# A change to a kernel

A Trainium2 kernel in raw Bass. Each change is traced through the code before it is run; then its result is given, and at the end why.

## The inputs

From the reference program:

~~~python
kernel_name = 'mk_xattn_ffn_d1_seqx_r4_c5d6ed'
~~~

The reference program's inputs, by name, type and shape:

~~~text
x: float32 [4, 512, 256]
ctx_1024: float32 [4, 512, 256]
L0_xattn_wq: float32 [256, 256]
L0_xattn_bq: float32 [256]
L0_xattn_wk: float32 [256, 256]
L0_xattn_bk: float32 [256]
L0_xattn_wv: float32 [256, 256]
L0_xattn_bv: float32 [256]
L0_xattn_wo: float32 [256, 256]
L0_xattn_bo: float32 [256]
L0_ffn_positions: int32 [256]
L0_ffn_theta: float32 [32]
L0_ffn_gamma1: float32 [256]
L0_ffn_gamma2: float32 [256]
L0_ffn_q_w: float32 [256, 1024]
L0_ffn_q_b: float32 [1024]
L0_ffn_k_w: float32 [256, 1024]
L0_ffn_k_b: float32 [1024]
L0_ffn_v_w: float32 [256, 1024]
L0_ffn_v_b: float32 [1024]
L0_ffn_o_w: float32 [1024, 256]
L0_ffn_o_b: float32 [256]
L0_ffn_router_w: float32 [256, 31]
L0_ffn_router_b: float32 [31]
L0_ffn_sh_w1: float32 [256, 256]
L0_ffn_sh_b1: float32 [256]
L0_ffn_sh_w2: float32 [256, 256]
L0_ffn_sh_b2: float32 [256]
L0_ffn_re_w1: float32 [31, 256, 256]
L0_ffn_re_b1: float32 [31, 256]
L0_ffn_re_w2: float32 [31, 256, 256]
L0_ffn_re_b2: float32 [31, 256]
~~~

## The kernel

This version passes the check below. Parts that the changes do not touch are left out, as marked.

~~~python
from contextlib import ExitStack
import numpy as np
import concourse.bass as bass
from concourse import mybir
from concourse.alu_op_type import AluOpType as ALU
F32 = mybir.dt.float32
F32R = mybir.dt.float32r
BF16 = mybir.dt.bfloat16
I32 = mybir.dt.int32
U32 = mybir.dt.uint32
ACT = mybir.ActivationFunctionType
AX = mybir.AxisListType
P = 128
B, S, D = 4, 512, 256
# ... lines 15 to 18 left out
H = 16
D1 = D // H
D2 = 64
W2 = H * D2
QUADS = B * H // 4
# ... lines 24 to 48 left out
    def sb(self, name, shape, dt=F32):
        return self.stack.enter_context(self.nc.sbuf_tensor(f"{self.tag}_{name}", shape, dt))
    def ps(self, name, cols=512):
        return self.stack.enter_context(self.nc.psum_tensor(f"{self.tag}_{name}", [P, cols], F32))
    def sem(self, name):
        self.sems.append(self.nc.alloc_semaphore(f"{self.tag}_{name}"))
        return self.sems[-1]
# ... lines 56 to 78 left out
def project1(nc, c, t):
    a = Alloc(nc, "p1")
    with a.stack:
# ... lines 82 to 112 left out
        def _(sp):
# ... lines 114 to 122 left out
            for u in range(4 * B):
                b, is_q, m = u // 4, u % 4 >= 2, u % 2
                sp.wait_ge(split, u + 1)
                dst = (t["qs1"] if is_q else t["ks1"])[b * H + 8 * m:b * H + 8 * m + 8]
                parts = [(high, 0), (low, D1), (high, 2 * D1)] if is_q else [(high, 0), (high, D1), (low, 2 * D1)]
                for src, row in parts:
                    sp.dma_start(dst[:, row:row + D1, :], src[:, u % 4, :].bitcast(F32)).then_inc(stack_out[u % 4], 16)
# ... lines 130 to 141 left out
        def _(act):
            for dst, name in ((wk, "L0_xattn_wk"), (wv, "L0_xattn_wv"), (wq, "L0_xattn_wq")):
                act.dma_start(dst[:, :, :], t[name].rearrange("(k p) n -> p k n", p=P)).then_inc(w_in, 16)
            for dst, name in ((bq, "L0_xattn_bq"), (bk, "L0_xattn_bk")):
                act.dma_start(dst[:, :], t[name]).then_inc(w_in, 16)
            act.dma_start(bv[:, :], t["L0_xattn_bv"].to_broadcast([P, D])).then_inc(w_in, 16)
            act.wait_ge(w_in, 16 * 6)
            act.activation(bq4[:, :], bq[:, :], ACT.Copy, scale=SCALE).then_inc(bq_scaled, 1)
            def turned_ctx(b):
                for k in range(DC):
                    n = DC * b + k
                    act.wait_ge(c_turned, n + 1)
                    act.activation(cT[:, k, S * b:S * b + S], tb[n % 2][:, :], ACT.Copy).then_inc(c_copied, 1)
            def unit(u):
# ... lines 156 to 161 left out
                act.activation(full[:, u % 4, :], qb[u % 2][:, :], ACT.Identity,
                               bias=(bq4 if is_q else bk)[:, m:m + 1], scale=SCALE if is_q else 1.0).then_inc(qk_full, 1)
# ... lines 164 to 180 left out
            for table, scaled in ((c.sin, c.sin_q), (c.cos, c.cos_q)):
                act.activation(scaled[:, :], table[:, :], ACT.Copy, scale=D2 ** -0.5)
# ... lines 183 to 287 left out
                        dve.tensor_add(vout[:, n % 4, j, :], vb[n % 2][:, D * j:D * j + D], bv[:, :]).then_inc(v_full, 1)
                parts(4 * b)
                parts(4 * b + 1)
                for k in range(DC):
                    n = DC * b + k
                    dve.wait_ge(x_turned, n + 1)
                    dve.tensor_copy(xT[:, k, S * b:S * b + S], tb[2 + n % 2][:, :]).then_inc(x_copied, 1)
                if b + 1 < B:
                    norm(b + 1)
                parts(4 * b + 2)
                parts(4 * b + 3)
def attention(nc, c, t, two):
    a = Alloc(nc, "a2" if two else "a1")
    stacks_q, stacks_k, values_d, out_d, sums_d = (
        t["qs2" if two else "qs1"], t["ks2" if two else "ks1"], t["vs2" if two else "vs1"], t["o2" if two else "o1"],
        t["s2"])
# ... lines 304 to 310 stand in the diff
    KS = D2 if two else SP1
# ... lines 312 to 318 stand in the diff
        km = a.sb("km", [ROWS, SLOTS, S], F32R)
        keep_q = a.sb("keep_q", [P, 1]) if two else None
        zero = None if two else a.sb("zero", [1, S])
        vals = a.sb("vals", [P, 2, SB, 4, D2 if two else 32])
        probs = a.sb("probs", [P, 8, PCOLS])
        junk = a.sb("junk", [P, SB, S], BF16)
        mx = a.sb("mx", [P, 2, SB])
        mxr = a.sb("mxr", [P, 2, SB], F32R)
        ones = a.sb("ones", [P, 32]) if two else None
        part = a.sb("part", [P, 8, S - P]) if two else None
        osb = a.sb("osb", [P, 2, S])
        ssb = a.sb("ssb", [P, 2, S]) if two else None
        sc = [a.ps("sc0"), a.ps("sc1")]
        sc.append(sc[0] if two else a.ps("sc2"))
        mrow = a.ps("mrow")
        st = a.ps("st", 1536)
        ob = a.ps("ob")
        sums = a.ps("sums") if two else None
        loaded = [a.sem(f"loaded{i}") for i in range(8)]
# ... lines 338 to 340 left out
        rows_set, masked, summed, split_dve, split_act = (a.sem(n) for n in ("rows_set", "masked", "summed", "split_dve", "split_act"))
        set_up, scored, reduced, maxed, turned, row_set, st_done, exp_done = (a.sem(n) for n in (
            "set_up", "scored", "reduced", "maxed", "turned", "row_set", "st_done", "exp_done"))
        pv_done, o_copied, s_copied = (a.sem(n) for n in ("pv_done", "o_copied", "s_copied"))
        first_in, inverted = a.sem("first_in"), a.sem("inverted")
        rec = a.sb("rec", [P, EARLY * S * H // P]) if two else None
        block = a.stack.enter_context(nc.Block())
        def ge(eng, sem, it, per_pass, const):
            if not isinstance(it, int):
                assert PEELED * per_pass + const > 0
                eng.wait_ge(sem, per_pass * it + const)
            elif per_pass * it + const > 0:
                eng.wait_ge(sem, per_pass * it + const)
        def steps(eng, step, last, end=PASSES):
            for s in range(8 * PEELED):
                step(s // 8, s % 8)
            with eng.Fori(PEELED, end) as it:
                for r in range(8):
                    step(it, r)
            for s in range(8 * end, last + 1):
                step(s // 8, s % 8)
        def there(it, r):
            return not isinstance(it, int) or 0 <= 8 * it + r < HEADS
        @block.sync
        def _(sp):
# ... lines 366 to 377 stand in the diff
                        sp.dma_start(km[0:SP1, r, :].bitcast(F32), stacks_k[8 * it + r]).then_inc(loaded[r], 16)
                        sp.dma_start(qm[KR:KR + 1, r, :].bitcast(F32), zero[:, :]).then_inc(loaded[r], 16)
            def load_values(it, j):
                ge(sp, pv_done, it, 8, 4 * j - 4)
                src = values_d[2 * it + j].rearrange("(kb p) d -> p kb d", p=P)
                if two:
                    sp.dma_start(vals[:, j % 2, :, :, :].rearrange("p kb h d -> p kb (h d)"), src).then_inc(v_loaded[j % 2], 16)
                else:
                    for kb in range(SB):
                        sp.dma_start(vals[:, j % 2, kb, :, 0:D1], src[:, kb, :].rearrange("p (h d) -> p h d", h=4))\
                          .then_inc(v_loaded[j % 2], 16)
            def load_experts(first, n):
                for k in range(DC):
                    sp.dma_start(c.w1[:, bass.ds(first, n), FF * k:FF * k + FF],
                                 t["L0_ffn_re_w1"][bass.ds(first, n), P * k:P * k + P, :].rearrange("e p n -> p e n"))\
                      .then_inc(c.w1_in, 16)
            def store_quad(it, j):
                for n in range(OUTS * j, OUTS * j + OUTS):
                    ge(sp, o_copied, it, 2 * OUTS, n + 1)
                    sp.dma_start(out_d[2 * OUTS * it + n], osb[:, n % 2, :]).then_inc(stored[n % 2], 16)
                if two:
                    ge(sp, s_copied, it, 2, j + 1)
                    sp.dma_start(sums_d[2 * it + j], ssb[0:P:32, j % 2, :]).then_inc(s_stored[j % 2], 16)
            def next_stage():
                if two:
                    for sl in range(2):
                        sp.wait_ge(s_stored[sl], 16 * EARLY * SB // 2)
                    sums = sums_d[0:EARLY * SB].rearrange("q h n -> (q h n)").rearrange("(p n) -> p n", p=P)
                    sp.dma_start(rec[:, :], sums).then_inc(first_in, 16)
                    sp.dma_start(c.ow[:, :, :], t["L0_ffn_o_w"].rearrange("(k p) n -> p k n", p=P)).then_inc(c.ow_in, 16)
                    return
                for sl in range(2):
                    sp.wait_ge(stored[sl], 16 * SB // 2)
                for m in range(DC):
                    heads = out_d[2 * m:2 * m + 2].rearrange("q h d n -> (q h) d n")
                    sp.dma_start(c.rT[:, 0, m, :], heads[:, D1:D1 + 1, :].to_broadcast([8, D1, S])).then_inc(first_in, 16)
                    sp.dma_start(c.oT[:, 0, m, :], heads[:, 0:D1, :]).then_inc(first_in, 16)
                sp.dma_start(c.wo[:, :, :], t["L0_xattn_wo"].rearrange("(k p) n -> p k n", p=P)).then_inc(c.small_in, 16)
                sp.dma_start(c.bo[:, :], t["L0_xattn_bo"].to_broadcast([P, D])).then_inc(c.small_in, 16)
                sp.dma_start(c.g1[:, :], t["L0_ffn_gamma1"].to_broadcast([P, D])).then_inc(c.small_in, 16)
                sp.dma_start(c.bqk[:, 0, :], t["L0_ffn_q_b"]).then_inc(c.small_in, 16)
                sp.dma_start(c.bqk[:, 1, :], t["L0_ffn_k_b"]).then_inc(c.small_in, 16)
                sp.dma_start(c.bv[:, :], t["L0_ffn_v_b"]).then_inc(c.small_in, 16)
                sp.dma_start(c.x[:, 0, :, :], t["x"][0].rearrange("(s p) d -> p s d", p=P)).then_inc(c.small_in, 16)
            sp.wait_ge(set_up, 4)
            sp.wait_ge(rows_set, 3)
            for n in range(2 * PEELED):
                load_stacks(n // 2, n % 2)
                if n >= 3:
                    store_quad(0, n - 3)
                if n:
                    load_values((n - 1) // 2, (n - 1) % 2)
            if two:
                load_experts(0, E - 4 * (PASSES - PEELED))
                sp.dma_start(c.w1[:, :, DC * FF:], t["L0_ffn_re_b1"]).then_inc(c.w1_in, 16)
            with sp.Fori(PEELED, PASSES) as it:
                for j in range(2):
                    load_stacks(it, j)
                    store_quad(it, j - 3)
                    load_values(it, j - 1)
                    if two:
                        load_experts(4 * it + (E - 4 * PASSES) + 2 * j, 2)
            load_values(PASSES - 1, 1)
            next_stage()
            for n in range(2 * PASSES - 3, 2 * PASSES):
                if two and n == 2 * PASSES - 1:
                    sp.wait_ge(inverted, 1)
                    sp.dma_start(t["r2"][0:EARLY * SB].rearrange("q h n -> (q h n)").rearrange("(p n) -> p n", p=P), rec[:, :])\
                      .then_inc(c.r2_out, 16)
                store_quad(n // 2, n % 2)
            for sl in range(2):
                sp.wait_ge(stored[sl], 16 * PASSES * OUTS)
                if two:
                    sp.wait_ge(s_stored[sl], 16 * PASSES)
        @block.gpsimd
        def _(pool):
            pool.memset(qm[KR if two else 0:ROWS, :, :].bitcast(F32), 0.0).then_inc(set_up, 1)
            pool.wait_ge(set_up, 1)
            if two:
                pool.memset(keep_q[:, :], 0.0).then_inc(set_up, 1)
                pool.memset(ones[:, :], 1.0).then_inc(set_up, 1)
                pool.wait_ge(set_up, 3)
                pool.memset(keep_q[0:D2, :], 1.0).then_inc(set_up, 1)
# ... lines 461 to 465 left out
            def select(cols):
                pool.nop(nofuse=True)
# ... lines 468 to 491 left out
        def _(pe):
            def score(out, sl, qb, n):
                q, k = slice(P * qb, P * qb + P), slice(0, n)
                if two:
                    pe.matmul(out, qa[:, sl, q], ka[:, sl, k], start=True, stop=False)
                return pe.matmul(out, qm[:, sl, q], km[:, sl, k], start=not two, stop=True)
            def shifted(sl, kb, half):
                out = st[:, KCOL[kb]:KCOL[kb] + KLEN[kb]]
                k, q = slice(P * kb, P * kb + P), slice(P * kb, S)
                if two and half == 0:
                    pe.matmul(out, ka[:, sl, k], qa[:, sl, q], start=True, stop=False)
                if half == 1:
                    return pe.matmul(out, km[:, sl, k], qm[:, sl, q], start=not two, stop=True)
            def values(n, j, it, kb):
                for hh in range(2 if two else 4):
                    hq = 2 * (j // 2) + hh if two else hh
                    M = D2 if two else 32
                    mm = pe.matmul(ob[M * hh:M * hh + M, P * kb:S], vals[:, n % 2, kb, hq, :],
                                   probs[:, (4 * n + hq) % 8, KCOL[kb]:KCOL[kb] + KLEN[kb]],
                                   start=(kb == 0), stop=(kb == (2 if two else 3)), tile_position=(0, M * hh))
                return mm
            def step(it, r):
                new, old, mid, late = there(it, r), there(it, r - 2), there(it, r - 1), there(it, r - 6)
# ... lines 515 to 522 stand in the diff
                    score(sc[0][:, :], sl, 3, S).then_inc(scored, 1)
                    if not two:
                        ge(pe, reduced, it, 24, 3 * r - 1)
                        score(sc[2][:, 0:2 * P], sl, 1, 2 * P).then_inc(scored, 1)
                if old:
                    ge(pe, row_set, it, 8, r - 1)
                    ge(pe, exp_done, it, 24, 3 * (h - 1) + 1)
                    shifted(osl, 0, 0)
                    shifted(osl, 0, 1).then_inc(st_done, 1)
                    ge(pe, exp_done, it, 24, 3 * (h - 1) + 2)
                    shifted(osl, 1, 0)
                    shifted(osl, 1, 1)
                    shifted(osl, 3, 0)
                if late:
                    n, j = (r - 6) // 4, (r - 6) % 4
                    if j == 0:
# ... lines 539 to 549 left out
                if not two and old:
                    shifted(osl, 3, 1).then_inc(st_done, 1)
                if late:
                    mm = values(n, j, it, kbs[0])
                if two and old:
                    shifted(osl, 3, 1).then_inc(st_done, 1)
# ... lines 556 to 575 left out
                if new:
                    if two:
                        ge(pe, reduced, it, 24, 3 * r + 1)
                        score(sc[2][:, 0:2 * P], sl, 1, 2 * P).then_inc(scored, 1)
                    ge(pe, reduced, it, 24, 3 * r)
                    score(sc[1][:, 0:3 * P], sl, 2, 3 * P)
                    score(sc[1][:, 3 * P:S], sl, 0, P).then_inc(scored, 1)
                if old:
                    ge(pe, exp_done, it, 24, 3 * h)
                    shifted(osl, 2, 0)
                    shifted(osl, 2, 1).then_inc(st_done, 1)
            pe.wait_ge(set_up, 4)
            pe.wait_ge(rows_set, 3)
            steps(pe, step, HEADS + 5)
        @block.scalar
        def _(act):
# ... lines 592 to 600 stand in the diff
                    h = r - 2
                    ge(act, st_done, it, 24, 3 * h + u + 1)
                    lo, hi = S * u, min(S * u + S, PCOLS)
                    act.activation(probs[:, h % 8, lo:hi], st[:, lo:hi], ACT.Exp).then_inc(exp_done, 1)
                if two and there(it, r + 1):
                    split(it, r + 1)
                if there(it, r - 2):
                    ge(act, pv_done, it, 8, 4 * ((r - 10) // 4) + 4)
                    exps(0)
                if there(it, r - 2):
                    exps(1)
                if there(it, r - 1):
                    h = r - 1
                    ge(act, turned, it, 8, h + 1)
                    act.activation(qm[KR:KR + 1, h % SLOTS, :], mrow[0:1, :], ACT.Copy).then_inc(row_set, 1)
                if there(it, r - 2):
                    exps(2)
                if not two and isinstance(it, int) and it == 1 and r < 3:
                    n = ("L0_ffn_q_w", "L0_ffn_k_w", "L0_ffn_v_w")[r]
                    act.dma_start(c.wqkv[:, r, :, :], t[n].rearrange("(k p) n -> p k n", p=P)).then_inc(c.wqkv_in, 16)
                p = r - 6
                if p % (4 // OUTS) == 4 // OUTS - 1 and there(it, p):
# ... lines 623 to 625 left out
                    act.activation(osb[:, n % 2, :], ob[:, :], ACT.Copy).then_inc(o_copied, 1)
                    if two and n % 2 == 1:
                        n = n // 2
                        ge(act, s_stored[n % 2], it, 16, 16 * (n // 2))
                        act.activation(ssb[:, n % 2, :], sums[:, :], ACT.Copy).then_inc(s_copied, 1)
            act.wait_ge(set_up, 4)
            if two:
                split(0, 0)
            steps(act, step, HEADS + 5, PASSES - 1 if two else PASSES)
        @block.vector
        def _(dve):
            def largest(it, r, src, qb):
                n = P * qb + P
                dve.nop(nofuse=True)
                return dve.tensor_tensor_reduce(
                    out=junk[:, qb, 0:n], in0=src, in1=c.mask_qk[:, S - n:S], scale=1.0, scalar=-3e38,
# ... lines 642 to 656 stand in the diff
                    largest(it, r, sc[0][:, :], 3).then_inc(reduced, 1)
                if two and there(it, r + 1):
                    split(it, r + 1)
                if there(it, r):
                    ge(dve, scored, it, 24, 3 * r + 2)
                    largest(it, r, sc[2][:, 0:2 * P], 1).then_inc(reduced, 1)
                    ge(dve, scored, it, 24, 3 * r + 3)
                    largest(it, r, sc[1][:, 0:3 * P], 2)
                    largest(it, r, sc[1][:, 3 * P:S], 0).then_inc(reduced, 1)
                    ge(dve, reduced, it, 24, 3 * r + 3)
                    ge(dve, turned, it, 8, r - 1)
                    dve.tensor_copy(mxr[:, r % 2, :], mx[:, r % 2, :]).then_inc(maxed, 1)
            dve.memset(km[KR if two else 0:ROWS, :, :].bitcast(F32), 0.0).then_inc(rows_set, 1)
            dve.wait_ge(rows_set, 1)
            dve.memset(km[KR:KR + 1, :, :].bitcast(F32), 1.0).then_inc(rows_set, 2)
            if two:
# ... lines 673 to 682 left out
        self.sem, self.n = sem, 0
# ... lines 684 to 693 left out
    dve.wait_ge(tick.sem, k)
    k = tick.add(dve.tensor_mul(out, out, v))
    dve.wait_ge(tick.sem, k)
    k = tick.add(dve.tensor_scalar(out, out, -0.5, 1.5, ALU.mult, ALU.add))
    dve.wait_ge(tick.sem, k)
    k = tick.add(dve.tensor_mul(out, out, inv))
    dve.wait_ge(tick.sem, k)
def project2(nc, c, t):
    a = Alloc(nc, "p2")
    with a.stack:
        oT, rT, x, wo, bo, g1, bqk, bv = c.oT, c.rT, c.x, c.wo, c.bo, c.g1, c.bqk, c.bv
        srec = a.sb("srec", [(B - 1) * H, S])
        x1, xn = a.sb("x1", [P, 2, SB, D]), a.sb("xn", [P, 2, SB, D])
        sq = a.sb("sq", [P, D])
        stats, mv = a.sb("stats", [P, TILES, 6]), a.sb("mv", [P, TILES, 2])
        r1, r2 = a.sb("r1", [P, 4, TILES]), a.sb("r2", [P, 4, TILES])
# ... lines 710 to 715 stand in the diff
        prod = a.sb("prod", [P, 2, 4, S])
        ROT = 4
        rot = a.sb("rot", [P, ROT, 2, S])
        vout = a.sb("vout", [P, 2, W2])
        op = [a.ps("op0"), a.ps("op1")]
        vb = [a.ps("vb0"), a.ps("vb1")]
        ub = [a.ps(f"ub{i}") for i in range(4)]
        s_in, r_out, small_in = a.sem("s_in"), a.sem("r_out"), c.small_in
        o_in = [a.sem(f"o_in{i}") for i in range(B)]
        x_in = [a.sem(f"x_in{i}") for i in range(B)]
        srec_done, xb_done = a.sem("srec_done"), a.sem("xb_done")
        projected, x1_done, xn_done, root_asked, rooted, squared = (a.sem(n) for n in (
# ... lines 728 to 733 stand in the diff
        v_mul, v_full, tick_s = a.sem("v_mul"), a.sem("v_full"), a.sem("tick")
        u_out = [a.sem(f"u_out{i}") for i in range(ROT)]
        v_out = [a.sem(f"v_out{i}") for i in range(2)]
        r_st = [a.sem(f"resid_out{i}") for i in range(2)]
        block = a.stack.enter_context(nc.Block())
        UNITS = 8
        def flat(x):
            return x.rearrange("p i d -> p (i d)")
        @block.sync
        def _(sp):
            sp.dma_start(srec[:, :], t["o1"][SB:, :, D1, :].rearrange("q h n -> (q h) n")).then_inc(s_in, 16)
            def load(b):
                if b >= 2:
                    sp.wait_ge(projected, SB * (b - 1))
                    sp.wait_ge(x1_done, SB * (b - 1))
                sp.dma_start(x[:, b % 2, :, :], t["x"][b].rearrange("(s p) d -> p s d", p=P)).then_inc(x_in[b], 16)
# ... lines 750 to 753 left out
                        sp.wait_ge(srec_done, 1)
                        sp.dma_start(t["r1"][SB:].rearrange("q h n -> (q h) n"), srec[:, :]).then_inc(r_out, 16)
                        sp.wait_ge(r_out, 16)
                    heads = t["r1"][q:q + 2].rearrange("q h (o n) -> (q h) o n", o=1)
                    sp.dma_start(rT[:, b % 2, m, :], heads.to_broadcast([8, D1, S])).then_inc(o_in[b], 16)
            def store(b):
                sp.wait_ge(xn_done, SB * (b + 1))
                for src, name in ((x1, "x1"), (xn, "xn")):
                    sp.dma_start(t[name][SB * b:SB * b + SB].rearrange("s p d -> p s d"), src[:, b % 2, :, :])\
                      .then_inc(r_st[b % 2], 16)
            load(1)
            store(0)
            for b in range(B):
                if b + 2 < B:
                    load(b + 2)
                for u in range(UNITS * b, UNITS * b + UNITS):
# ... lines 770 to 777 stand in the diff
                    sp.wait_ge(v_full, 2 * (i + 1))
                    sp.dma_start(t["vs2"][SB * b:SB * b + SB, P * (i % SB):P * (i % SB) + P, :].rearrange("g p d -> p g d"),
                                 vout[:, i % 2, :].rearrange("p (g d) -> p g d", g=4)).then_inc(v_out[i % 2], 16)
                if b + 1 < B:
                    store(b + 1)
            for i in range(2):
# ... lines 784 to 790 stand in the diff
                act.activation(wh[i][:, :, :], c.wqkv[:, i, :, :], ACT.Copy).then_inc(split_h, 1)
            def aside(b, n):
                cols = slice(SB * b, SB * b + SB)
                if n == 3:
                    act.wait_ge(root_asked, 2 * b + 1)
                    act.activation(r1[:, 1, cols], r1[:, 0, cols], ACT.Sqrt).then_inc(rooted, 1)
                if n == 4:
                    act.wait_ge(shifted, b + 1)
                    if b >= 2:
                        act.wait_ge(r_st[b % 2], 32 * (b // 2))
                    for i in range(SB):
                        m = SB * b + i
                        act.activation(xn[:, b % 2, i, :], x1[:, b % 2, i, :], ACT.Identity, bias=shift[:, m:m + 1],
                                       scale=r1[:, 3, m:m + 1]).then_inc(xf_done, 1)
                    for i in range(SB):
                        m = SB * b + i
                        act.wait_ge(xf_done, m + 1)
                        if m:
                            act.wait_ge(squared, m)
                        act.activation(sq[:, :], xn[:, b % 2, i, :], ACT.Square, accum_out=ssum[:, m:m + 1]).then_inc(squared, 1)
                if n == 5:
                    act.wait_ge(root_asked, 2 * b + 2)
                    act.activation(r2[:, 1, cols], r2[:, 0, cols], ACT.Sqrt).then_inc(rooted, 1)
            def parts(b):
                for k in range(DC):
                    act.wait_ge(t_done, DC * b + k + 1)
                    act.activation(xh[:, k, b % 2, :], op[k][:, :], ACT.Copy).then_inc(h_copied, 1)
            def value_half(n):
                i, half = n // 2, n % 2
                act.wait_ge(v_mul, n + 1)
# ... lines 821 to 826 stand in the diff
            for n in range(3, 6):
                aside(0, n)
            parts(0)
            for b in range(B):
                for n in range(UNITS):
# ... lines 832 to 839 stand in the diff
                pe.wait_ge(small_in, 16 * 7)
                for i in range(SB):
                    n = SB * b + i
                    bank = op[i // 2]
                    for m in range(DC):
                        pe.wait_ge(c.o_scaled, DC * b + m + 1)
                        if n >= SB and i % 2 == 0 and m == 0:
                            pe.wait_ge(x1_done, n - 2)
                        mm = pe.matmul(bank[:, D * (i % 2):D * (i % 2) + D], oT[:, b % 2, m, P * i:P * i + P],
                                       wo[:, m, :], start=(m == 0), stop=(m == DC - 1))
                    mm.then_inc(projected, 1)
            def turn(b):
                pe.wait_ge(xn_done, SB * (b + 1))
                for k in range(DC):
                    for i in range(SB):
                        mm = pe.transpose(op[k][:, P * i:P * i + P], xn[:, b % 2, i, P * k:P * k + P], c.ident[:, :])
                    mm.then_inc(t_done, 1)
            def unit(u):
                b, g, i = u // UNITS, u % UNITS // 2, u % 2
                if u < 2:
                    pe.wait_ge(split_l, i + 1)
                if u >= 2:
                    pe.wait_ge(prods, 4 * (u - 1))
                for half in range(2):
                    cols = slice(2 * P * g + P * half, 2 * P * g + P * half + P)
                    bank = ub[2 * (u % 2) + half]
# ... lines 866 to 871 left out
            def value_half(n):
                i, half = n // 2, n % 2
                b, cols = i // SB, slice(S * half, S * half + S)
                toks = slice(P * (i % SB), P * (i % SB) + P)
                if n == 0:
                    pe.wait_ge(split_l, 3)
# ... lines 878 to 880 left out
                pe.matmul(vb[half][:, :], ones[:, :], bvp[:, cols], start=True, stop=False)
                for k in range(DC):
                    for xt, wt in ((xh, wh[2]), (xh, wl[2]), (xlo, wh[2])):
                        mm = pe.matmul(vb[half][:, :], xt[:, k, b % 2, toks], wt[:, k, cols], start=False,
# ... lines 885 to 888 left out
            for b in range(B):
                pe.wait_ge(parts_done, DC * (b + 1))
                for n in range(UNITS):
                    unit(UNITS * b + n)
                    if n == UNITS - 1 and b + 1 < B:
                        turn(b + 1)
                    value_half(UNITS * b + n)
                    if n == 1 and b + 1 < B:
                        outputs(b + 1)
        @block.gpsimd
        def _(pool):
            def aside(b, n):
                if n == 0:
                    pool.wait_ge(o_in[b], 16 * 2 * DC)
                    for m in range(DC):
                        pool.tensor_tensor(oT[:, b % 2, m, :], oT[:, b % 2, m, :], rT[:, b % 2, m, :], ALU.mult).then_inc(c.o_scaled, 1)
                if n == 1:
                    if b:
                        pool.wait_ge(x_in[b], 16)
                    else:
                        pool.wait_ge(small_in, 16 * 7)
                    for i in range(SB):
# ... lines 911 to 917 stand in the diff
                        .then_inc(rotated, 1)
            def low_weight(i):
                pool.wait_ge(split_h, i + 1)
                pool.tensor_tensor(wl[i][:, :, :], c.wqkv[:, i, :, :], wh[i][:, :, :].bitcast(F32), ALU.subtract).then_inc(split_l, 1)
            pool.memset(ones[:, :].bitcast(F32), 1.0).then_inc(bias_set, 1)
            pool.wait_ge(bias_set, 1)
            pool.memset(bvp[:, :].bitcast(F32), 0.0).then_inc(bias_set, 1)
            aside(0, 1)
            for i in range(3):
                low_weight(i)
            for b in range(B):
                for n in range(UNITS):
                    unit(UNITS * b + n)
                    if b + 1 < B:
                        aside(b + 1, n)
        @block.vector
        def _(dve):
# ... lines 935 to 965 left out
                    for i in range(SB):
                        m = SB * b + i
                        dve.scalar_tensor_tensor(out=xn[:, b % 2, i, :], in0=xn[:, b % 2, i, :], scalar=r2[:, 3, m:m + 1],
                                                 in1=g1[:, :], op0=ALU.mult, op1=ALU.mult).then_inc(xn_done, 1)
            def parts(b):
                for k in range(DC):
                    dve.wait_ge(h_copied, DC * b + k + 1)
                    dve.tensor_sub(xlo[:, k, b % 2, :], op[k][:, :], xh[:, k, b % 2, :].bitcast(F32)).then_inc(parts_done, 1)
            def unit(u):
                g, is_k = u % UNITS // 2, u % 2
                dve.wait_ge(unit_done, u + 1)
                cos, sin = (c.cos, c.sin) if is_k else (c.cos_q, c.sin_q)
                for n, (half, table) in enumerate(((0, cos), (1, sin), (0, sin), (1, cos))):
                    if u >= 2:
                        dve.wait_ge(rotated, 2 * (u - 2) + n // 2 + 1)
# ... lines 981 to 986 stand in the diff
            dve.wait_ge(bias_set, 3)
            dve.tensor_sub(bvp[32:33, :], bv[:, :], bvp[0:1, :].bitcast(F32)).then_inc(bias_set, 1)
            for n in range(2, 5):
                aside(0, n)
            dve.wait_ge(s_in, 16)
            dve.reciprocal(srec[:, :], srec[:, :]).then_inc(srec_done, 1)
            for n in range(5, 7):
                aside(0, n)
            parts(0)
            for b in range(B):
                for n in range(UNITS):
                    if n == UNITS - 1 and b + 1 < B:
                        parts(b + 1)
# ... lines 1000 to 1007 stand in the diff
        CH = W2 // P
        RING = 5
        srec = a.sb("srec", [P, (B - EARLY) * H * S // P])
        oT, rT = a.sb("oT", [P, RING, S]), a.sb("rT", [P, RING, S])
        ow = c.ow
        ob, g2, sb2 = (a.sb(n, [P, D]) for n in ("ob", "g2", "sb2"))
        rb, sb1 = a.sb("rb", [P, E]), a.sb("sb1", [P, FF // P])
        rw = a.sb("rw", [P, DC, E])
        sw1, sw2 = a.sb("sw1", [P, DC, FF]), a.sb("sw2", [P, FF // P, D])
        ao, an = a.sb("ao", [P, 2, SB, D]), a.sb("an", [P, 2, SB, D])
        ssum, r2 = a.sb("ssum", [P, TILES]), a.sb("r2", [P, 4, TILES])
        anT = a.sb("anT", [P, DC, S])
        hid = a.sb("hid", [P, FF // P, S])
        op, tp, hp, yp = ([a.ps(f"{n}{i}") for i in range(2)] for n in ("op", "tp", "hp", "yp"))
        s_in, srec_done, r_out, small_in = (a.sem(n) for n in ("s_in", "srec_done", "r_out", "small_in"))
# ... lines 1023 to 1037 left out
        def _(sp):
# ... lines 1039 to 1042 left out
            def batch(b):
                for g in range(CH * b, CH * b + CH):
# ... lines 1045 to 1059 left out
                    for h in range(2):
                        sp.dma_start(rT[D2 * h:D2 * h + D2, g % RING, :],
                                     t["r2"][g // 2, 2 * (g % 2) + h:2 * (g % 2) + h + 1, :].to_broadcast([D2, S]))\
# ... lines 1063 to 1073 left out
        def _(act):
            act.wait_ge(o_scaled, 2)
            for dst, name, pat in ((rw, "L0_ffn_router_w", "(k p) n -> p k n"),
                                   (sw1, "L0_ffn_sh_w1", "(k p) n -> p k n"), (sw2, "L0_ffn_sh_w2", "(k p) n -> p k n")):
                act.dma_start(dst[:, :, :], t[name].rearrange(pat, p=P)).then_inc(small_in, 16)
            for dst, name in ((ob, "L0_ffn_o_b"), (g2, "L0_ffn_gamma2"), (sb2, "L0_ffn_sh_b2"), (rb, "L0_ffn_router_b")):
                act.dma_start(dst[:, :], t[name].to_broadcast([P, dst.shape[1]])).then_inc(small_in, 16)
# ... lines 1081 to 1100 left out
            def post(b):
                for k in range(DC):
# ... lines 1103 to 1105 left out
                    act.activation(anT[:, k, :], tp[k][:, :], ACT.Copy).then_inc(t_copied, 1)
# ... lines 1107 to 1180 left out
        def _(pool):
# ... lines 1182 to 1187 left out
            def scale(b):
# ... lines 1189 to 1193 left out
            for b in range(B):
                scale(b)
# ... lines 1196 to 1246 left out
def route(nc, c, t):
    a = Alloc(nc, "rt")
    with a.stack:
# ... lines 1250 to 1331 left out
        def _(dve):
# ... lines 1333 to 1338 left out
            for dst, src in ((e_nof, e_no), (j_nof, j_no), (t_nof, t_no), (row_nof, row_no), (p_nof, p_no)):
                dve.tensor_copy(dst[:, :], src[:, :]).then_inc(numbers, 1)
# ... lines 1341 to 1396 left out
def experts(nc, c, t):
    a = Alloc(nc, "ex")
    with a.stack:
# ... lines 1400 to 1413 left out
        def ge(eng, sem, it, per_pass, const):
            if not isinstance(it, int):
                assert PEELED * per_pass + const > 0
                eng.wait_ge(sem, per_pass * it + const)
            elif per_pass * it + const > 0:
                eng.wait_ge(sem, per_pass * it + const)
# ... lines 1420 to 1431 left out
        def _(pool):
            def step(it, r):
                sl = r % 4
                ge(pool, turned, it, 4, r - 3)
                pool.tensor_copy(idc[:, sl:sl + 1], c.ids[:, bass.ds(4 * it + r, 1)]).then_inc(id_set, 1)
                ge(pool, id_set, it, 4, r + 1)
                pool.nop(nofuse=True)
                pool.indirect_dma_start(out=xg[:, sl, :], out_offset=None, in_=t["an"],
                                        in_offset=bass.IndirectOffsetOnAxis(ap=idc[:, sl:sl + 1], axis=0)).then_inc(gathered[sl], 16)
# ... lines 1441 to 1450 left out
        def _(pe):
            def step(it, r):
                if there(it, r):
                    sl = r % 4
                    ge(pe, gathered[sl], it, 16, 16)
                    ge(pe, x_copied, it, 4, r - 1)
                    for k in range(DC):
                        mm = pe.transpose(tb[r % 2][:, P * k:P * k + P], xg[:, sl, P * k:P * k + P], c.ident[:, :])
# ... lines 1459 to 1481 left out
        def _(act):
            def step(it, r):
# ... lines 1484 to 1491 left out
                if there(it, r - 2):
# ... lines 1493 to 1495 left out
                    act.activation(y[:, n % 4, :], yb[n % 2][:, 0:D], ACT.Copy).then_inc(y_copied, 1)
# ... lines 1497 to 1507 left out
def combine(nc, c, t, out):
    a = Alloc(nc, "cb")
    with a.stack:
# ... lines 1511 to 1546 left out
        def _(act):
            for b in range(B):
                act.wait_ge(g_turned, b + 1)
                act.activation(gateT[:, S * b:S * b + S], gt_b[b % 2][0:E, :], ACT.Copy).then_inc(g_copied, 1)
# ... lines 1551 to 1567 left out
        @block.sync
        def _(sp):
            sp.dma_start(b2[:, :], t["L0_ffn_re_b2"]).then_inc(b2_in, 16)
            for i in range(TILES):
                sp.wait_ge(summed, ADDS * (i + 1))
                sp.dma_start(out[i // SB, P * (i % SB):P * (i % SB) + P, :], c.base[:, i, :]).then_inc(out_s, 16)
            sp.wait_ge(out_s, 16 * TILES)
NAMES = ["x", "ctx_1024", "L0_xattn_wq", "L0_xattn_bq", "L0_xattn_wk", "L0_xattn_bk", "L0_xattn_wv",
         "L0_xattn_bv", "L0_xattn_wo", "L0_xattn_bo", "L0_ffn_theta", "L0_ffn_gamma1", "L0_ffn_gamma2",
         "L0_ffn_q_w", "L0_ffn_q_b", "L0_ffn_k_w", "L0_ffn_k_b", "L0_ffn_v_w", "L0_ffn_v_b", "L0_ffn_o_w",
         "L0_ffn_o_b", "L0_ffn_router_w", "L0_ffn_router_b", "L0_ffn_sh_w1", "L0_ffn_sh_b1", "L0_ffn_sh_w2",
         "L0_ffn_sh_b2", "L0_ffn_re_w1", "L0_ffn_re_b1", "L0_ffn_re_w2", "L0_ffn_re_b2"]
def program(nc, t, out):
    def scratch(name, shape, dt=F32):
        t[name] = nc.dram_tensor(name, shape, dt).ap()
    scratch("qs1", (B * H, SP1, S))
# ... lines 1584 to 1591 stand in the diff
    scratch("r2", (QUADS, 4, S))
    scratch("an", (TOK, D))
    scratch("ye", (P * NT, D))
    scratch("r1", (QUADS, 4, S))
    scratch("x1", (TILES, P, D))
    scratch("xn", (TILES, P, D))
    c = Alloc(nc, "keep")
    c.keep = c
    with c.stack:
        c.w1_loads = 2 * (1 + 2 * (B * H // 8 - 2)) + 1
        c.w1_in, c.w2_in, c.wqkv_in = c.sem("w1_in"), c.sem("w2_in"), c.sem("wqkv_in")
        c.small_in, c.o_scaled, c.r2_out, c.ow_in = (c.sem(n) for n in ("small_in", "o_scaled", "r2_out", "ow_in"))
        make_identities(nc, c)
        rope = Alloc(nc, "rope")
        with rope.stack:
            c.cos, c.sin, c.cos_q, c.sin_q = (rope.sb(n, [P, S]) for n in ("cos", "sin", "cos_q", "sin_q"))
            project1(nc, c, t)
            c.wqkv = rope.sb("wqkv", [P, 3, DC, W2])
# ... lines 1610 to 1630 left out
def kernel(**inputs):
# ... lines 1632 to 1636 left out
    for n in ("L0_ffn_q_w", "L0_ffn_k_w", "L0_ffn_q_b", "L0_ffn_k_b"):
        w = x[n].reshape(-1, 4, 4, D2 // 2, 2)
# ... lines 1639 to 1654 left out
~~~

## The check

Each version is built for the chip and then run in the instruction-level simulator with its race detector on. The run must end, and the outputs must be finite and agree with the reference within bounds. A version can fail by a data race, a semaphore race, a deadlock, NaN or inf, wrong values, a read of memory that it has not written, or a refusal by the build. The simulator fills memory that was never written with NaN and refuses most reads of bytes that still belong to an earlier tile. The race detector takes semaphore waits and drains, with what follows from them, as order. Queue order serves between TensorE's matmuls and transposes, except in the row-tile case below; on another engine it does not order a compute instruction's write after an earlier compute instruction's read, whatever the distance. It also counts as data races, when nothing orders them, two engines on one PSUM bank and 32-partition quadrant, reads included; two matmuls from different row tiles of one tiling mode into one bank and quadrant; and two Pool instructions in which different Q7 cores both read or both write the same 16 partitions, the cores being counted from each operand's start partition. A wait on an engine's compute instruction covers its earlier compute instructions. Most reads of SBUF or PSUM bytes last written under another tensor's name are refused, padding included.

## Change 1, to the kernel above

~~~diff
--- before.py
+++ after.py
@@ -304,7 +304,7 @@
     HEADS = B * H
     PASSES = HEADS // 8
     PEELED = 2
-    NLOAD = 2 if two else 3
+    NLOAD = 3
     NV = 1 if two else SB
     KR = 64
     ROWS = P
@@ -312,7 +312,6 @@
     SLOTS = 4 if two else 8
     OUTS = 2 if two else 1
     with a.stack:
-        raw = a.sb("raw", [P, 4, S]) if two else None
         qa = a.sb("qa", [P, SLOTS, S], F32R) if two else None
         ka = a.sb("ka", [P, SLOTS, S], F32R) if two else None
         qm = a.sb("qm", [ROWS, SLOTS, S], F32R)
@@ -366,12 +365,10 @@
             def load_stacks(it, j):
                 for r in range(4 * j, 4 * j + 4):
                     if two:
-                        ge(sp, split_dve, it, 32, 4 * (r - 3))
-                        sp.nop(nofuse=True)
-                        ge(sp, split_act, it, 16, 2 * (r - 3))
-                        sp.nop(nofuse=True)
-                        sp.dma_start(raw[0:D2, r % 4, :], stacks_q[8 * it + r]).then_inc(loaded[r], 16)
-                        sp.dma_start(raw[D2:P, r % 4, :], stacks_k[8 * it + r]).then_inc(loaded[r], 16)
+                        ge(sp, st_done, it, 24, 3 * (r - SLOTS) + 3)
+                        sp.dma_start(qa[:, r % SLOTS, :].bitcast(F32), stacks_q[8 * it + r]).then_inc(loaded[r], 16)
+                        sp.dma_start(ka[0:D2, r % SLOTS, :].bitcast(F32), stacks_k[8 * it + r][0:D2, :]).then_inc(loaded[r], 16)
+                        sp.dma_start(km[0:D2, r % SLOTS, :].bitcast(F32), stacks_k[8 * it + r][D2:P, :]).then_inc(loaded[r], 16)
                     else:
                         ge(sp, st_done, it, 24, 3 * (r - 8) + 3)
                         sp.dma_start(qm[0:SP1, r, :].bitcast(F32), stacks_q[8 * it + r]).then_inc(loaded[r], 16)
@@ -515,8 +512,9 @@
                 h, sl, osl = r - 2, r % SLOTS, (r - 2) % SLOTS
                 if new:
                     if two:
-                        ge(pe, split_dve, it, 32, 4 * r + 4)
-                        ge(pe, split_act, it, 16, 2 * r + 2)
+                        pe.wait_ge(loaded[r], 16 * NLOAD * (it + 1))
+                        ge(pe, split_dve, it, 8, r + 1)
+                        ge(pe, split_act, it, 8, r + 1)
                     else:
                         pe.wait_ge(loaded[r], 16 * NLOAD * (it + 1))
                     ge(pe, reduced, it, 24, 3 * r - (1 if two else 2))
@@ -592,9 +590,7 @@
             def split(it, r):
                 sl = r % SLOTS
                 act.wait_ge(loaded[r % 8], 16 * NLOAD * (it + r // 8 + 1))
-                ge(act, st_done, it, 24, 3 * (r - 4) + 3)
-                act.activation(ka[0:D2, sl, :], raw[D2:P, r % 4, :], ACT.Copy).then_inc(split_act, 1)
-                act.activation(qm[0:KR + 1, sl, :], raw[0:KR + 1, r % 4, :], ACT.Identity, scale=keep_q[0:KR + 1, 0:1])\
+                act.activation(qm[0:KR + 1, sl, :], qa[0:KR + 1, sl, :].bitcast(F32), ACT.Identity, scale=keep_q[0:KR + 1, 0:1])\
                    .then_inc(split_act, 1)
             def step(it, r):
                 def exps(u):
@@ -642,15 +638,8 @@
                     op0=ALU.add, op1=ALU.max, accum_out=mx[:, r % 2, qb:qb + 1])
             def split(it, r):
                 sl = r % SLOTS
-                q, k = raw[0:D2, r % 4, :], raw[D2:P, r % 4, :]
                 dve.wait_ge(loaded[r % 8], 16 * NLOAD * (it + r // 8 + 1))
-                ge(dve, st_done, it, 24, 3 * (r - 4) + 3)
-                dve.tensor_copy(qa[0:D2, sl, :], q).then_inc(split_dve, 1)
-                dve.tensor_copy(ka[D2:P, sl, :], k).then_inc(split_dve, 1)
-                ge(dve, split_dve, it, 32, 4 * r + 1)
-                dve.tensor_sub(qa[D2:P, sl, :], q, qa[0:D2, sl, :].bitcast(F32)).then_inc(split_dve, 1)
-                ge(dve, split_dve, it, 32, 4 * r + 2)
-                dve.tensor_sub(km[0:D2, sl, :], k, ka[D2:P, sl, :].bitcast(F32)).then_inc(split_dve, 1)
+                dve.tensor_copy(ka[D2:P, sl, :], ka[0:D2, sl, :].bitcast(F32)).then_inc(split_dve, 1)
             def step(it, r):
                 if there(it, r):
                     ge(dve, scored, it, 24, 3 * r + 1)
@@ -710,6 +699,8 @@
         ssum = a.sb("ssum", [P, TILES])
         shift = a.sb("shift", [P, TILES])
         xh, xlo = a.sb("xh", [P, DC, 2, S], F32R), a.sb("xlo", [P, DC, 2, S], F32R)
+        roth = c.wqkv[:, 0:2, :, :].rearrange("p i k (u n) -> p (i k u) n", n=S)\
+            .rearrange("p (r h) n -> p r h n", h=2).bitcast(F32R)
         wh = [a.sb(f"wh{i}", [P, DC, W2], F32R) for i in range(3)]
         wl = [a.sb(f"wl{i}", [P, DC, W2], F32R) for i in range(3)]
         bvp, ones = a.sb("bvp", [33, W2], F32R), a.sb("ones", [33, P], F32R)
@@ -728,6 +719,7 @@
             "projected", "x1_done", "xn_done", "root_asked", "rooted", "squared"))
         t_done, h_copied, parts_done, split_h, split_l = (a.sem(n) for n in (
             "t_done", "h_copied", "parts_done", "split_h", "split_l"))
+        rot_high, rot_low = a.sem("rot_high"), a.sem("rot_low")
         unit_done, prods, rotated = (a.sem(n) for n in ("unit_done", "prods", "rotated"))
         xf_done = a.sem("xf_done")
         bias_set, shifted = a.sem("bias_set"), a.sem("shifted")
@@ -770,8 +762,13 @@
                     g, is_k = u % UNITS // 2, u % 2
                     dst = t["ks2" if is_k else "qs2"][b * H + 4 * g:b * H + 4 * g + 4]
                     for half in range(2):
-                        sp.wait_ge(rotated, 2 * u + half + 1)
-                        sp.dma_start(dst[:, 32 * half:32 * half + 32, :], rot[:, u % ROT, half, :]).then_inc(u_out[u % ROT], 16)
+                        sp.wait_ge(rot_high, 2 * u + half + 1)
+                        sp.dma_start(dst[:, 32 * half:32 * half + 32, :], roth[:, u % ROT, half, :].bitcast(F32))\
+                          .then_inc(u_out[u % ROT], 16)
+                    for half in range(2):
+                        sp.wait_ge(rot_low, 2 * u + half + 1)
+                        sp.dma_start(dst[:, D2 + 32 * half:D2 + 32 * half + 32, :], rot[:, u % ROT, half, :])\
+                          .then_inc(u_out[u % ROT], 16)
                     if u % 2 == 0:
                         continue
                     i = u // 2
@@ -784,7 +781,7 @@
                 sp.wait_ge(r_st[i], 16 * 2 * B // 2)
                 sp.wait_ge(v_out[i], 16 * TILES // 2)
             for i in range(ROT):
-                sp.wait_ge(u_out[i], 16 * 2 * UNITS * B // ROT)
+                sp.wait_ge(u_out[i], 16 * 4 * UNITS * B // ROT)
         @block.scalar
         def _(act):
             def high_weight(i):
@@ -821,6 +818,14 @@
                 if i >= 2 and not half:
                     act.wait_ge(v_out[i % 2], 16 * (i // 2))
                 act.activation(vout[:, i % 2, S * half:S * half + S], vb[half][:, :], ACT.Copy).then_inc(v_full, 1)
+            def rotated_high(u):
+                if u == 0:
+                    act.wait_ge(split_l, 3)
+                if u >= ROT:
+                    act.wait_ge(u_out[u % ROT], 64 * (u // ROT))
+                for half in range(2):
+                    act.wait_ge(rotated, 2 * u + half + 1)
+                    act.activation(roth[:, u % ROT, half, :], rot[:, u % ROT, half, :], ACT.Copy).then_inc(rot_high, 1)
             act.wait_ge(c.wqkv_in, 16 * 3)
             for i in range(3):
                 high_weight(i)
@@ -832,8 +837,11 @@
                     if n == UNITS - 1 and b + 1 < B:
                         parts(b + 1)
                     value_half(UNITS * b + n)
+                    if b + n:
+                        rotated_high(UNITS * b + n - 1)
                     if b + 1 < B:
                         aside(b + 1, n)
+            rotated_high(UNITS * B - 1)
         @block.tensor
         def _(pe):
             def outputs(b):
@@ -911,7 +919,7 @@
                         pool.tensor_tensor(x[:, b % 2, i, :], x[:, b % 2, i, :], bo[:, :], ALU.add).then_inc(xb_done, 1)
             def unit(u):
                 if u >= ROT:
-                    pool.wait_ge(u_out[u % ROT], 32 * (u // ROT))
+                    pool.wait_ge(u_out[u % ROT], 64 * (u // ROT))
                 for half, op in ((0, ALU.subtract), (1, ALU.add)):
                     pool.wait_ge(prods, 4 * u + 2 * half + 2)
                     pool.tensor_tensor(rot[:, u % ROT, half, :], prod[:, u % 2, 2 * half, :], prod[:, u % 2, 2 * half + 1, :], op)\
@@ -981,6 +989,11 @@
                     dve.scalar_tensor_tensor(out=prod[:, u % 2, n, :], in0=ub[2 * (u % 2) + half][:, :],
                                              scalar=bqk[:, is_k, 2 * g + half:2 * g + half + 1], in1=table[:, :],
                                              op0=ALU.add, op1=ALU.mult).then_inc(prods, 1)
+            def rotated_low(u):
+                for half in range(2):
+                    dve.wait_ge(rot_high, 2 * u + half + 1)
+                    dve.tensor_sub(rot[:, u % ROT, half, :].bitcast(F32R), rot[:, u % ROT, half, :],
+                                   roth[:, u % ROT, half, :].bitcast(F32)).then_inc(rot_low, 1)
             dve.wait_ge(small_in, 16 * 7)
             dve.wait_ge(bias_set, 2)
             dve.tensor_copy(bvp[0:1, :], bv[:, :]).then_inc(bias_set, 1)
@@ -1000,8 +1013,11 @@
                     if n == 6 and b + 1 < B:
                         aside(b + 1, n)
                     unit(UNITS * b + n)
+                    if b + n:
+                        rotated_low(UNITS * b + n - 1)
                     if n < 6 and b + 1 < B:
                         aside(b + 1, n)
+            rotated_low(UNITS * B - 1)
 def mix(nc, c, t):
     a = Alloc(nc, "mx")
     with a.stack:
@@ -1584,8 +1600,8 @@
     scratch("ks1", (B * H, SP1, S))
     scratch("vs1", (QUADS, S, 4 * D1))
     scratch("o1", (QUADS, 4, 32, S))
-    scratch("qs2", (B * H, D2, S))
-    scratch("ks2", (B * H, D2, S))
+    scratch("qs2", (B * H, 2 * D2, S))
+    scratch("ks2", (B * H, 2 * D2, S))
     scratch("vs2", (QUADS, S, 4 * D2))
     scratch("o2", (B * H // 2, 2 * D2, S))
     scratch("s2", (QUADS, 4, S))
~~~

### Trace

1. The hunks in order.
   - `NLOAD = 3` in both stages. `raw` is removed.
   - `load_stacks` writes `qa`, `ka[0:D2]` and `km[0:D2]` by DMA behind `st_done`, where it wrote `raw` behind `split_dve`/`split_act`.
   - PE waits on `loaded` and on one split increment per head from each of ACT and DVE. ACT `split` keeps only the `qm` write. DVE `split` keeps only the copy of `ka` to its upper half.
   - `project2`: view `roth` over `c.wqkv[:, 0:2]`, semaphores `rot_high` and `rot_low`, four stores per unit, final count 16\*4\*UNITS\*B/ROT, ACT `rotated_high`, Pool wait 64 per round, DVE `rotated_low`.
   - `qs2` and `ks2` grow to 128 rows.

2. Shape and bytes of `roth`. The slice is 2 x 2 x 1024 fp32 per partition, so (i k u) is 8 with n=512, then r=4, h=2. It covers `roth[:, 0:4, 0:2, :]` exactly. Are the weights still being read? `rotated_high(0)` waits `split_l` 3. Pool increments `split_l` after its `subtract` read of `c.wqkv`, and only after `split_h`, which follows ACT's own reads. The third weight lies outside the view.

3. Slot reuse in `project2`.
   - Unit 0: Pool writes `rot`, ACT waits `rotated` 1 and 2, and DVE waits `rot_high` 1 and 2 and subtracts in place. SP stores the high halves after `rot_high` and the low halves after `rot_low`.
   - Unit 4: Pool and ACT both wait `u_out[0]` 64, four DMAs of 16.
   - Unit 31: round 7 waits 448. The final wait is 16\*4\*8 = 512, eight rounds of 64. Counts agree.

4. Can the new calls block one another? DVE `rotated_low(n-1)` after `unit(n)` needs ACT's iteration n up to `rotated_high(n-1)`, which needs `value_half(n)`. For n=4, ACT waits `v_out[0]` 16, and SP issues that store after unit 1's high and low stores. Those come from ACT iteration 2 and DVE iteration 2. No loop forms in the printed lines.

5. Attention arithmetic. `qa` holds q high and low, `ka` holds k high twice, `qm` holds q high plus row 64, and `km` holds k low plus ones in row 64. The products are qh\*kh + ql\*kh + qh\*kl, as before. Row 64 of `qm` is `qa[64]` times `keep_q` 0. `km` rows 64 and up come from the memsets. The DVE copy reads partitions 0-63 and writes 64-127 with one input, so no two-input quadrant issue arises.

6. Counts and overwrites in attention. Three DMAs give 48 per head on `loaded[r]`, matching `16 * NLOAD`. Splits give 8 per pass each, matching `ge(pe, split_dve, it, 8, r + 1)`. ACT and DVE lost their `st_done` waits, but the load of head r is itself behind `3 * (r - SLOTS) + 3`, which is PE finished with head r-4. PE had waited for both splits of that head. The order follows through `loaded`.

7. The moved wait sits in SP's single in-order queue, so what stands behind it? Per quad Q, SP runs `load_stacks(Q)`, `store_quad(Q-3)`, `load_values(Q-1)`. The old wait was for the split of head 4Q-1, done in ACT step 4Q-2. The new one is for `st_done` of head 4Q-1, which PE gives only at the end of step 4Q+1.
   - Q=1: head 7 needs `st_done` 12, head 3, PE step 5. Values are first needed at step 6, so `load_values(0, 0)` in time.
   - Q=2: head 11 needs head 7, PE step 9. The late part there uses quad 0's values, already issued.

8. Q=3, in the peeled prologue, n=3: `load_stacks(1, 1)` comes before `store_quad(0, 0)`. Its r=7 waits `24*1 + 3*(7-4) + 3` = 36 on `st_done`, thus all of heads 0 to 11. Head 11 is `old` at PE step 13 (it=1, r=5), behind `ge(pe, row_set, it, 8, r - 1)` = 12. The twelfth `row_set` is head 11's, issued by ACT in step 12, since `h = r - 1`.

9. Does ACT reach step 12? In stage two OUTS is 2, so outputs are copied where p % 2 == 1, p = r - 6. Step 7 gives output 0, step 9 output 1, step 11 (p=5) output 2, into `osb[:, 0, :]`. Output 0 lies in that same slot and is stored by `store_quad(0, 0)`, which SP has not issued: it is behind the r=7 wait. The guard on `stored[n % 2]` falls in the omitted lines just above the copy. Its presence is required by the printed ones: `osb` has two slots, SP's `stored[n % 2]` increments track them, and without the guard output 2 would overwrite output 0 before SP reads it. The printed twin for `ssb` has this form, `ge(act, s_stored[n % 2], it, 16, 16 * (n // 2))`. So ACT at step 11 needs `stored[0]` 16.

10. Is there any way round the ring? In step 11 ACT has already issued `row_set` for head 10 and the exps of head 9, so PE can finish head 10 in step 12, and SP can load head 14 (r=6, `st_done` 33). PE step 13 then needs `row_set` 12.
    - SP waits on PE for head 11.
    - PE waits on ACT step 12.
    - ACT waits in step 11 on the store of output 0.
    - That store waits in SP's queue behind the load.

    No timing breaks this. Before the change SP needed only the split of head 11, done in ACT step 10, so the store was issued before step 11 ended.

11. Would the `ssb` wait do the same? Quad 2's copy is the first to need `s_stored`, at ACT step 17, later than the stop. Attention one is untouched: its load waits for head r-8 and NLOAD stays 3.

12. Weighing. No race, shape or space fault appears in `project2` or the new operands; freeing `raw` returns space in attention two. The stop in attention two at ACT step 11 holds on every schedule. Its one unseen link is the `osb` reuse wait, and if that were missing the passing version would already race. The forecast is a hang in the second attention stage.

Verdict before the run: it deadlocks (chance of passing: 4 in 100).

### Result

The version deadlocked.

~~~text
DeadlockException: Deadlock detected!
simulate(): machine quiescent with 25 timeline(s) still parked — deadlock:
  Core 0: PE waits for ACT, ACT waits for SP, SP waits for PE.
  The program has branches, so an instruction said to be still to come may never run.
  Core 0: PE is stuck at I-6341 (Matmult, kernel.py:506): a2_o_copied (Sem135) is 2 and must be >= 3. ACT I-7125 (Activation, kernel.py:622) would add 1, but ACT is stuck at it; 13 more instructions would add to it.
  Core 0: ACT is stuck at I-7125 (Activation, kernel.py:622): a2_stored0 (Sem117) is 0 and must be >= 16. SP I-5211 (DMACopy, kernel.py:394) would add 16, but comes 6 instructions after I-5203, where SP is stuck; 5 more instructions would ad
~~~

## Trying a fix

Steps 8 to 10 found this: ACT wants `a2_stored0` 16 and has 0; PE wants `a2_o_copied` 3 and has 2; SP stands six instructions before the store. The repair must issue `store_quad` before `load_stacks`, in the peeled prologue and in the `Fori` body alike, keeping the new `st_done` wait.

~~~diff
--- before.py
+++ after.py
@@ -420,7 +420,7 @@
             sp.wait_ge(rows_set, 3)
             for n in range(2 * PEELED):
-                load_stacks(n // 2, n % 2)
                 if n >= 3:
                     store_quad(0, n - 3)
+                load_stacks(n // 2, n % 2)
                 if n:
                     load_values((n - 1) // 2, (n - 1) % 2)
@@ -430,6 +430,6 @@
             with sp.Fori(PEELED, PASSES) as it:
                 for j in range(2):
+                    store_quad(it, j - 3)
                     load_stacks(it, j)
-                    store_quad(it, j - 3)
                     load_values(it, j - 1)
                     if two:
~~~

Quad Q-3 is copied by ACT step 4Q-3, before head 4Q is wanted, so its store can precede that load. The next store follows PE step 4Q+1, while ACT first needs it at step 4Q+3. Counts and space are unchanged. Stage one gets the same order; its heads 4Q onward are first scored at step 4Q. The remaining risk is a hidden race or wrong value in the new operands, which seems small. Chance of passing: 86 in 100.

The patched version passed the check.

The run confirms that both attention stages finish with the stores first; on a chip the patched version was not run. It cures the fault and keeps the `st_done` guard. The try credits steps 8 to 10 with too much: that PE waits for `a2_o_copied` 3 comes from the message, not from those steps. No run tested the two hunks apart. Attention one, which had no such ring, gets the order too: its load of head 4Q gives up running ahead of `store_quad(Q-3)`. An `if two` at both places would keep that overlap.

## Why change 1 failed

The rule comes from the code and the message: one SP queue blocks at its first unmet wait, whatever stands behind it. Before the change, the load of head 15 waited only for the splits of head 11, which ACT and DVE each issue in their step 10, before output 2 needs its slot. A chip would hang too (not run); the Trainium skill's page on debugging hangs lists unsatisfiable semaphore waits as a cause.

The trace in hindsight. The forecast was right. Steps 7 to 9 decided it: the later guard ahead of the store, and `stored[0]` 16 at ACT step 11.

Step 10 misplaces two stops. "PE can finish head 10 in step 12" is false: PE stops in step 12 on `o_copied` 3, before the last `st_done` of head 10, not on `row_set` 12 in step 13. The wait itself is in left-out lines; the message shows it, and `ob` is one bank that head 6 may overwrite only after output 2 is copied. "SP can load head 14" is false: its 33 is never reached, so "SP waits on PE for head 11" should be head 10. "PE waits on ACT step 12" is false too: the copy that PE waits for is the one in ACT step 11. The ring's members and the blocked store stand, and the patched version, which only moves the stores ahead of the loads, passes.

Step 9 rested on a left-out wait; the message confirms it.

To carry over. When a load's guard in an in-order queue moves to a later consumer event, check whether that event depends on anything queued behind the load, counting output slots and single PSUM banks as well as input slots.
